# A change to a kernel

A Trainium2 kernel in raw Bass. Each change is traced through the code before it is run; then its result is given, and at the end why.

## The inputs

From the reference program:

~~~python
kernel_name = 'mk_xattn_seq_d1_seqx_r2_7c8501'
~~~

The reference program's inputs, by name, type and shape:

~~~text
x: float32 [8, 512, 1024]
ctx_2048: float32 [8, 512, 1024]
mask_Bx1x2048_bf1: bool [8, 1, 1024]
L0_xattn_Wq: float32 [512, 512]
L0_xattn_bq: float32 [512]
L0_xattn_Wk: float32 [512, 512]
L0_xattn_bk: float32 [512]
L0_xattn_Wv: float32 [512, 512]
L0_xattn_bv: float32 [512]
~~~

## The kernel

This version passes the check below. Parts that the changes do not touch are left out, as marked.

~~~python
from contextlib import ExitStack
import concourse.bass as bass
from concourse import mybir
F32 = mybir.dt.float32
F32R = mybir.dt.float32r
U8 = mybir.dt.uint8
ALU = mybir.AluOpType
ACT = mybir.ActivationFunctionType
AX_X = mybir.AxisListType.X
AX_XY = mybir.AxisListType.XY
P = 128
EPS = 1e-5
MASKED = 2.0 ** 127
def wait(eng, sem, value):
    if isinstance(value, int) and value <= 0:
        return
    eng.wait_ge(sem, value)
def settled_wait(eng, sem, value):
    wait(eng, sem, value)
    if not isinstance(value, int):
        eng.nop(nofuse=True)
class Maxima:
    HD = 32
    GH = P // HD
    QH = 512
    MASK_ROW, MAX_ROW, ROWS = 3 * HD, 3 * HD + 1, 3 * HD + 3
    JOBS = 16
    SUM_PAIR = 0
    HI, LO, MAX, HALVES = 0, 8, 16, 32
    def __init__(self, nc, ctx, T, scratch):
        GH = self.GH
        self.KT = T // P
        self.scratch = scratch
        self.nc = nc
        def sb(name, shape, dt):
            return ctx.enter_context(nc.sbuf_tensor(name, shape, dt))
        def psum(name, shape):
            return ctx.enter_context(nc.psum_tensor(name, shape, F32))
        def sem(name):
            return ctx.enter_context(nc.semaphore(name))
        self.q_sb = sb("q_sb", [P, GH, T], F32R)
        self.k_sb = sb("k_sb", [P, GH, T], F32R)
# ... lines 43 to 48 stand in the diff
        self.qk_in = [sem(f"qk_in{i}") for i in range(GH)]
        self.maxrow_in = [sem(f"maxrow_in{i}") for i in range(GH)]
        self.max_ready = sem("max_ready")
        self.max_taken = sem("max_taken")
        self.maxima_clear = sem("maxima_clear")
        self.parts_done = sem("parts_done")
# ... lines 55 to 60 stand in the diff
        pool.memset(self.q_sb[self.MASK_ROW:self.ROWS, :, :].bitcast(F32), 1.0).then_inc(self.ones_done, 1)
        pool.wait_ge(self.ones_done, 2)
        pool.memset(self.ones[:, :], 1.0).then_inc(self.ones_done, 1)
        pool.memset(self.maxima[:, :], 0.0).then_inc(self.maxima_clear, 1)
    def load_qk(self, sp, g, j):
        GH, HD = self.GH, self.HD
        q_hi, q_lo, k_hi, k_lo, v_t, mask_f, mask_b = self.scratch
        gg, s = g + j // GH, j % GH
        rows = bass.ds(gg * P + s * HD, HD)
        wait(sp, self.score_ready, self.JOBS * (4 * g + j - GH + 1))
        for part, (q_src, k_src) in enumerate(((q_hi, k_hi), (q_hi, k_lo), (q_lo, k_hi))):
            at = slice(part * HD, (part + 1) * HD)
            sp.dma_start(self.q_sb[at, s, :].bitcast(F32), q_src[rows, :]).then_inc(self.qk_in[s], 16)
            sp.dma_start(self.k_sb[at, s, :].bitcast(F32), k_src[rows, :]).then_inc(self.qk_in[s], 16)
        sp.dma_start(self.k_sb[self.MASK_ROW:self.MASK_ROW + 1, s, :].bitcast(F32),
                     mask_b[bass.ds(gg, 1), :]).then_inc(self.qk_in[s], 16)
    def load_maxrow(self, sp, g, j):
        s = j % self.GH
        sp.wait_ge(self.rows_done, 4 * g + j + 1)
        for b in range(P // self.HD):
            to = self.q_sb[self.MAX_ROW:self.ROWS, s, :].bitcast(F32).rearrange("a (n b c) -> a n b c", b=P // self.HD,
                                                                               c=self.HD)
            sp.dma_start(to[:, :, b, :], self.turned[b * self.HD:b * self.HD + 2 * self.KT, :]
                         ).then_inc(self.maxrow_in[s], 16)
    def max_job(self, pe, g, j, n):
# ... lines 86 to 88 left out
        wait(pe, self.max_taken, self.JOBS * head + n - 3)
        t, half = n // 2, n % 2
        cols = slice(half * self.QH, (half + 1) * self.QH)
        pe.matmul(self.qk_max[:, (t + 1) % 2, half, :], self.q_sb[0:self.MAX_ROW, s, t * P:(t + 1) * P],
                  self.k_sb[0:self.MAX_ROW, s, cols], start=True, stop=True).then_inc(self.max_ready, 1)
    def take_max(self, dve, g, j, n):
        head = 4 * g + j
        dve.wait_ge(self.max_ready, self.JOBS * head + n + 1)
        if n == 0:
            wait(dve, self.rows_done, head)
# ... lines 99 to 101 left out
    def take_rows(self, dve, g, j):
        head, KT = 4 * g + j, self.KT
        dve.wait_ge(self.max_taken, self.JOBS * (head + 1))
        halves = self.maxima[:, self.HALVES:self.HALVES + 2 * KT].rearrange("p (n o) -> p n o", o=2)
        dve.tensor_reduce(self.maxima[:, self.MAX:self.MAX + KT], halves, AX_X, ALU.max).then_inc(self.parts_done, 1)
        dve.tensor_reduce(self.maxima[:, self.HI:self.HI + KT].bitcast(F32R),
# ... lines 108 to 110 left out
        with self.nc.allow_low_precision(reason="the low part of a float32r pair"):
            dve.tensor_reduce(self.maxima[:, self.LO:self.LO + KT].bitcast(F32R),
                              self.maxima[:, 0:self.HD].rearrange("p (t n) -> p n t", n=KT)[:, :, 0:3:2],
                              AX_X, ALU.add, negate=True).then_inc(self.parts_done, 1)
        dve.wait_ge(self.parts_done, 3 * head + 3)
        if not (isinstance(head, int) and head == 0):
            last = j - 1
            dve.wait_ge(self.maxrow_in[last % self.GH], 64 * (g + last // self.GH + 1))
        dve.transpose(self.turned[:, :], self.maxima[:, 0:self.HD]).then_inc(self.rows_done, 1)
# ... lines 120 to 123 left out
def before_in_bank(i):
    at = i - 1
    while bank_of(at % TILES_PER_GROUP) != bank_of(i):
        at -= 1
    return at
def project(nc, x, kv, mask, wqT, bq, wkT, bk, wvT, bv, scratch, norm_ab, mx):
    B, C, T = x.shape
    CT = C // P
    TT = T // P
    HALF = 512
    NH = T // HALF
    HD = 32
    HEADS = C // HD
# ... lines 137 to 143 stand in the diff
        def sb(name, shape, dt):
            return ctx.enter_context(nc.sbuf_tensor(name, shape, dt))
        def sem(name):
            return ctx.enter_context(nc.semaphore(name))
        w_hi = sb("w_hi", [P, 3, CT, C], F32R)
        w_lo = sb("w_lo", [P, 3, CT, C], F32R)
        raw = sb("raw", [P, 4, T], F32)
        in_hi = sb("in_hi", [P, 2 * CT, T], F32R)
# ... lines 152 to 158 stand in the diff
        bqk = sb("bqk", [P, 2, CT], F32)
        bv_sb = sb("bv_sb", [P, C], F32)
        sum4 = sb("sum4", [P, CT], F32)
        sq4 = sb("sq4", [P, CT], F32)
        sums = sb("sums", [P, B * CT], F32)
        sqs = sb("sqs", [P, B * CT], F32)
        nval = sb("nval", [P, B], F32)
        rn = sb("rn", [P, B], F32)
        mean = sb("mean", [P, B * CT], F32)
# ... lines 168 to 178 stand in the diff
        raw_in = [sem(f"raw_in{i}") for i in range(4)]
        mask_in = sem("mask_in")
        hi_done = sem("hi_done")
        lo_done = sem("lo_done")
        mask_done = sem("mask_done")
        maskrow_done = sem("maskrow_done")
        nval_done = sem("nval_done")
        xm_done = sem("xm_done")
        sq_done = sem("sq_done")
        stat_done = sem("stat_done")
        mm_done = sem("mm_done")
# ... lines 190 to 196 stand in the diff
        block = ctx.enter_context(nc.Block())
        def over_batches(eng, body):
            body(0, first=True)
            with eng.Fori(1, B - 1) as b:
                body(b)
            body(B - 1, last=True)
        @block.sync
# ... lines 204 to 209 stand in the diff
            def load_kv(b, r):
                settled_wait(sp, lo_done, 8 * b + 1 + r)
                sp.wait_ge(xm_done, 4 * b + 1 + r)
                sp.dma_start(raw[:, r, :], channels(kv, b, r)).then_inc(raw_in[r], 16)
            def channels(src, b, r):
                if isinstance(b, int):
                    return src[b, r * P:(r + 1) * P, :]
                return src[bass.ds(b, 1), r * P:(r + 1) * P, :].rearrange("a p t -> (a p) t")
            def load_mask(b):
                settled_wait(sp, mask_done, b)
                row = mask[b] if isinstance(b, int) else mask[bass.ds(b, 1)].rearrange("a o t -> (a o) t")
                sp.dma_start(mask_u8[:, :], row.broadcast_to([P, T])).then_inc(mask_in, 16)
            def store_masks(b):
                sp.wait_ge(maskrow_done, b + 1)
                for g in range(CT):
                    sp.dma_start(mask_f[bass.ds(b * CT + g, 1), :], mask_sb[0:1, :]).then_inc(mask_stored, 16)
                    sp.dma_start(mask_b[bass.ds(b * CT + g, 1), :],
                                 mask_row.bitcast(F32)).then_inc(mask_stored, 16)
            def store(b, n, o):
                sp.wait_ge(evac_done, TPB * b + TILES * n + 2 * o + 2)
                rows = bass.ds(b * C + o * P, P)
                hi, lo = ((q_hi, q_lo), (k_hi, k_lo))[n]
                sp.dma_start(hi[rows, :], out_hi[:, o % 2, :].bitcast(F32)).then_inc(stored[o % 2], 16)
                sp.dma_start(lo[rows, :], out_lo[:, o % 2, :].bitcast(F32)).then_inc(stored[o % 2], 16)
            def store_v(b, part):
                sp.wait_ge(evac_done, TPB * b + 2 * TILES + (part + 1) * TT // 2)
                tiles = slice(part * TT // 2, (part + 1) * TT // 2)
                for g in range(CT):
# ... lines 238 to 247 stand in the diff
            load_w(1, wkT)
            load_w(2, wvT)
            def body(b, first=False, last=False):
                if last:
                    for s in stored:
                        sp.wait_ge(s, 4 * 32)
                    sp.wait_ge(mask_stored, B * CT * 32)
                    mx.load_qk(sp, 0, 0)
                for o in range(CT):
                    if first and o < 2:
                        load_kv(b, 2 * o)
                        load_kv(b, 2 * o + 1)
                    if first and o == 2:
                        store_masks(0)
                    if not last and o == 2:
                        load_mask(b + 1)
                    if not last and o == 3:
                        for r in range(CT):
                            load_x(b + 1, r)
                    store(b, 0, o)
                    if last and o < 2:
                        mx.load_qk(sp, 0, o + 1)
                for o in range(CT):
                    if not last and o == 3:
                        store_masks(b + 1)
                    store(b, 1, o)
                if last:
                    mx.load_maxrow(sp, 0, 0)
                else:
                    for r in range(CT):
                        load_kv(b + 1, r)
                for part in range(2):
                    store_v(b, part)
# ... lines 281 to 293 stand in the diff
            def part_hi(b, first, r):
                wait(act, mm_done, TPB * b - TPB + TILES if first == 0 else TPB * b)
                act.wait_ge(raw_in[r], 32 * b + (16 if first == 0 else 32))
                act.activation(in_hi[:, first + r, :], raw[:, r, :], ACT.Copy).then_inc(hi_done, 1)
            def square(b, r):
                act.wait_ge(xm_done, 4 * b + r + 1)
                if r == 0:
                    wait(act, stat_done, 2 * b)
                act.activation(xm[:, :], xm[:, :], ACT.Square, accum_out=sq4[:, r:r + 1]).then_inc(sq_done, 1)
            def evacuate_hi(b, n, i):
                o, half = i // NH, i % NH
                t = TILES * n + i
                act.wait_ge(mm_done, TPB * b + t + 1)
                if half == 0:
# ... lines 308 to 317 stand in the diff
                    if first and 1 <= i <= CT:
                        square(0, i - 1)
                    if first and i == CT - 1:
                        weight_hi(1)
                    if first and i in (CT, CT + 1):
                        part_hi(0, 4, 2 * (i - CT))
                        part_hi(0, 4, 2 * (i - CT) + 1)
                    if not first and i < CT:
# ... lines 326 to 335 stand in the diff
                else:
                    for r in range(CT):
                        square(b + 1, r)
# ... lines 339 to 353 stand in the diff
                dve.tensor_reduce(nval[:, bass.ds(b, 1)], mask_sb[:, :], AX_X, ALU.add).then_inc(nval_done, 1)
            def part_lo(b, first, r):
                dve.wait_ge(hi_done, 8 * b + first + r + 1)
                wait(dve, mm_done, TPB * b - TPB + TILES if first == 0 else TPB * b)
                dve.tensor_tensor(in_lo[:, first + r, :], raw[:, r, :], in_hi[:, first + r, :].bitcast(F32),
                                  ALU.subtract).then_inc(lo_done, 1)
            def times_mask(b, r):
                settled_wait(dve, sq_done, 4 * b + r)
                if r == 0:
                    wait(dve, stat_done, 2 * b)
                wait(dve, mask_done, b + 1)
                dve.tensor_tensor_reduce(xm[:, :], raw[:, r, :], mask_sb[:, :], 1.0, 0.0, ALU.mult,
                                         ALU.add, sum4[:, r:r + 1]).then_inc(xm_done, 1)
            def keep_sums(b):
                dve.wait_ge(xm_done, 4 * b + 4)
                dve.tensor_copy(sums[:, bass.ds(b * CT, CT)], sum4[:, :]).then_inc(stat_done, 1)
                settled_wait(dve, sq_done, 4 * b + 4)
                dve.tensor_copy(sqs[:, bass.ds(b * CT, CT)], sq4[:, :]).then_inc(stat_done, 1)
            def evacuate_lo(b, n, i):
                o, half = i // NH, i % NH
                t = TILES * n + i
                dve.wait_ge(outhi_done, 2 * TILES * b + t + 1)
                if half == 0:
                    wait(dve, stored[o % 2], 32 * (4 * b + 2 * n + o // 2))
                cols = slice(half * HALF, (half + 1) * HALF)
                dve.scalar_tensor_tensor(out_lo[:, o % 2, cols], ps[t % BANKS][:, :], bqk[:, n, o:o + 1],
                                         out_hi[:, o % 2, cols].bitcast(F32), ALU.add,
                                         ALU.subtract).then_inc(evac_done, 1)
            def evacuate_v(b, i):
                t = 2 * TILES + i
                settled_wait(dve, mm_done, TPB * b + t + 1)
                wait(dve, v_stored, 32 * CT * b)
                dve.tensor_tensor(v_sb[:, :, i, :], ps[t % BANKS][:, :].rearrange("p (h d) -> p h d", d=HD),
                                  bv_sb[:, :].rearrange("p (h d) -> p h d", d=HD),
                                  ALU.add).then_inc(evac_done, 1)
            def norm():
                dve.wait_ge(stat_done, 2 * B)
                dve.wait_ge(nval_done, B)
                dve.reciprocal(rn[:, :], nval[:, :]).then_inc(chain, 1)
                dve.wait_ge(chain, 1)
                by_batch = rn[:, :].rearrange("p (b o) -> p b o", o=1).broadcast_to([P, B, CT])
# ... lines 395 to 401 left out
                dve.tensor_tensor(sqs[:, :], var[:, :], mean2[:, :], ALU.subtract).then_inc(root, 1)
# ... lines 403 to 408 left out
                                         ALU.mult).then_inc(chain, 1)
                dve.wait_ge(chain, 7)
            def first_heads(t):
                if t == MAX0:
                    dve.wait_ge(mx.maxima_clear, 1)
                if MAX0 <= t < MAX0 + mx.KT:
                    for n in (2 * (t - MAX0), 2 * (t - MAX0) + 1):
                        mx.take_max(dve, 0, 0, n)
                if t == ROWS0:
                    mx.take_rows(dve, 0, 0)
                if t == ROWS1:
                    mx.take_rows(dve, 0, 1)
                if MAX1 <= t < MAX1 + mx.KT:
# ... lines 422 to 431 stand in the diff
                    evacuate_lo(b, 0, i)
                    if first and i < CT:
                        times_mask(0, i)
                    if first and i == CT - 1:
                        weight_lo(1)
                    if first and i in (CT, CT + 1):
                        part_lo(0, 4, 2 * (i - CT))
                        part_lo(0, 4, 2 * (i - CT) + 1)
                    if not first and i < CT:
                        part_lo(b, 4, i)
                    if last:
                        first_heads(i)
                if first:
# ... lines 445 to 451 stand in the diff
                    if not last and i == CT:
                        take_mask(b + 1)
                    if last:
                        first_heads(TILES + i)
                for i in range(TT):
                    evacuate_v(b, i)
                    if not last and i < CT:
                        times_mask(b + 1, i)
                    if not last and i == CT:
                        keep_sums(b + 1)
                    if last:
                        first_heads(2 * TILES + i)
                    if last and i == CT:
# ... lines 465 to 467 left out
        def _(pe):
            def products(b, t, pairs):
                wait(pe, evac_done, TPB * b + t - BANKS + 1)
                for n, (lhsT, rhs) in enumerate(pairs):
                    mm = pe.matmul(ps[t % BANKS][:, :], lhsT, rhs, start=(n == 0), stop=(n == len(pairs) - 1))
                mm.then_inc(mm_done, 1)
            def parts(a_hi, a_lo, b_hi, b_lo):
                return [(a_hi, b_hi), (a_hi, b_lo), (a_lo, b_hi)]
            def first_heads(t):
                if t == MAX0:
                    pe.wait_ge(mx.ones_done, 3)
                if MAX0 <= t < MAX0 + mx.KT:
                    for n in (2 * (t - MAX0), 2 * (t - MAX0) + 1):
                        mx.max_job(pe, 0, 0, n)
                if MAX1 <= t < MAX1 + mx.KT:
                    for n in (2 * (t - MAX1), 2 * (t - MAX1) + 1):
# ... lines 484 to 493 stand in the diff
                        for c in range(CT):
                            pairs += parts(w_hi[:, n, c, out], w_lo[:, n, c, out],
                                           in_hi[:, 4 * n + c, cols], in_lo[:, 4 * n + c, cols])
                        products(b, TILES * n + i, pairs)
# ... lines 498 to 504 stand in the diff
                    for c in range(CT):
                        pairs += parts(in_hi[:, 4 + c, rows], in_lo[:, 4 + c, rows],
                                       w_hi[:, 2, c, :], w_lo[:, 2, c, :])
                    products(b, 2 * TILES + i, pairs)
                    if last:
                        first_heads(2 * TILES + i)
            over_batches(pe, body)
def attend(nc, x, out, scratch, sum_rows, recip_rows, norm_ab, mx):
    B, C, T = x.shape
    HD, GH, QH, JOBS, ROWS = mx.HD, mx.GH, mx.QH, mx.JOBS, mx.ROWS
    NG = B * C // P
    KT = T // P
    TILES = ((0, 1, 2, 3), (4, 5, 6, 7))
    PHASES = len(TILES)
    SCALE = float(HD) ** -0.5
    assert GH == 4 and KT == 8 and T == 2 * QH and JOBS == 2 * KT
# ... lines 521 to 523 left out
    with ExitStack() as ctx:
        def sb(name, shape, dt):
            return ctx.enter_context(nc.sbuf_tensor(name, shape, dt))
        def psum(name, shape):
            return ctx.enter_context(nc.psum_tensor(name, shape, F32))
        def sem(name):
            return ctx.enter_context(nc.semaphore(name))
        v_sb = sb("v_sb_", [P, GH, KT * HD], F32)
        vv_sb = sb("vv_sb", [P, GH, KT, 2 * HD], F32)
        probs = sb("probs", [P, 2, KT, T], F32)
# ... lines 534 to 549 left out
        table = sb("table", [P, 1], F32)
        recip_c = sb("recip_c", [P, T // HD], F32)
        score = psum("score", [P, 3, QH])
        q_sb, k_sb, qk_max, pv, ones = mx.q_sb, mx.k_sb, mx.qk_max, mx.pv, mx.ones
        max_taken, score_ready, pv_taken, maxrow_in = mx.max_taken, mx.score_ready, mx.pv_taken, mx.maxrow_in
# ... lines 555 to 577 left out
        table_back = sem("table_back")
# ... lines 579 to 605 left out
        HEADS = GH * NG
# ... lines 607 to 614 left out
        def exists(f):
            return not isinstance(f, int) or f >= 0
# ... lines 617 to 625 left out
        def halves():
            return [slice(h * QH, (h + 1) * QH) for h in range(2)]
        @block.sync
        def _(sp):
            def load_v(g, j):
                gg, s = g + j // GH, j % GH
                wait(sp, vsq_ready, 2 * (4 * g + j - GH + 1))
                sp.dma_start(v_sb[:, s, :], v_t[bass.ds(gg * P, P), s * KT * HD:(s + 1) * KT * HD]
                             ).then_inc(v_in[s], 16)
            def regroup(f):
                wait(sp, scaled, 2 * f)
                for j in range(GH):
                    settled_wait(sp, pv_taken, 4 * f + j + 1)
                    for n, cols in enumerate(halves()):
                        for dst, at in ((mean_raw, 2 * n), (sq_raw, 2 * n + 1)):
                            sp.dma_start(dst[j * HD:(j + 1) * HD, cols], pv_sb[at * HD:(at + 1) * HD, j, :]
                                         ).then_inc(regrouped[j], 16)
            def sums_to_queries(f):
                sp.wait_ge(sums_taken, 2 * f + 2)
                sp.dma_start(sum_rows[bass.ds(f * GH, GH), :], sum_sb[0:P:HD, :]).then_inc(sums_stored, 16)
                sp.wait_ge(sums_stored, 16 * (f + 1))
                wait(sp, recipm_done, f)
# ... lines 648 to 651 left out
            def recip_to_channels(f):
# ... lines 653 to 655 left out
                settled_wait(sp, recip_stored, 16 * (f + 1))
                wait(sp, scaled, 2 * f)
                for h in range(GH):
                    sp.dma_start(recip[h * HD:(h + 1) * HD, :],
                                 recip_rows[bass.ds(f * GH + h, 1), :].broadcast_to([HD, T])
                                 ).then_inc(recip_in, 16)
            def load_x(f):
                wait(sp, out_stored, 16 * f)
                sp.dma_start(x_sb, x_rows[bass.ds(f * P, P), :]).then_inc(x_in, 16)
            def load_last():
                sp.wait_ge(score_ready, TILES_PER_GROUP * LAST + 2 * KT)
                sp.dma_start(mask_last, mask_f[LAST:LAST + 1, :].broadcast_to([P, T])).then_inc(mask_last_in, 16)
                sp.wait_ge(first_added, 2 * (4 * LAST + ALONE + 1))
                sp.wait_ge(pv_done, PHASES * (4 * LAST + ALONE + 1))
                sp.dma_start(x_last, x_rows[LAST * P:(LAST + 1) * P, :]).then_inc(x_last_in, 16)
            def store_last(half):
                cols = halves()[half]
                sp.wait_ge(last_out, half + 1)
                sp.dma_start(out_rows[LAST * P:(LAST + 1) * P, cols], x_last[:, cols]).then_inc(last_stored, 16)
# ... lines 675 to 680 stand in the diff
                for j in range(GH):
                    if has_head(g, j + 1):
                        mx.load_maxrow(sp, g, j + 1)
                    if has_head(g, j + 3):
                        mx.load_qk(sp, g, j + 3)
                        load_v(g, j + 3)
                    if j == 0 and exists(g - 1):
                        regroup(g - 1)
                    if j == 1 and exists(g - 1):
                        sums_to_queries(g - 1)
                    if j == 2 and exists(g - 1):
                        recip_to_channels(g - 1)
                    if j == 3 and exists(g - 2):
                        store_out(g - 2)
                    if j == 3 and exists(g - 1):
                        load_x(g - 1)
# ... lines 697 to 706 left out
        def _(pe):
            def scores(g, j, kt, half):
                if kt == 0 and half == 0:
                    pe.wait_ge(maxrow_in[j], 64 * (g + 1))
                i = 2 * KT * j + 2 * kt + half
                n = i % TILES_PER_PHASE
                if is_last(g) and j >= ALONE:
                    if n == 3:
                        pe.wait_ge(max_taken, JOBS * HEADS)
                    pe.wait_ge(probs_ready, TILES_PER_GROUP * g + (i - 5 if n == 7 else i - n))
                else:
                    wait(pe, probs_ready, TILES_PER_GROUP * g + before_in_bank(i) + 1)
                pe.matmul(score_at(g, j, i), k_sb[0:ROWS, j, kt * P:(kt + 1) * P],
                          q_sb[0:ROWS, j, halves()[half]], start=True, stop=True).then_inc(score_ready, 1)
            def products(g, j, p):
                head = 4 * g + j
                pe.wait_ge(probs_ready, 2 * KT * head + 2 * TILES[p][-1] + 2)
                if p == 0:
                    pe.wait_ge(vsq_ready, 2 * (head + 1))
                    wait(pe, pv_taken, head)
                for kt in TILES[p]:
                    for half, cols in enumerate(halves()):
                        mm = pe.matmul(pv[64 * half:64 * half + 64, :], vv_sb[:, j, kt, :],
                                       probs[:, j % 2, kt, cols], start=(kt == 0), stop=(kt == KT - 1))
                mm.then_inc(pv_done, 1)
            def sums(f, jobs):
                late = (GH - LATE) if is_last(f) else 0
                pe.wait_ge(totalled, 4 * f + 4 - late)
                wait(pe, late_total, late)
                pe.wait_ge(max_taken, jobs)
                for half, cols in enumerate(halves()):
                    for h in range(GH):
                        mm = pe.matmul(qk_max[h * HD:(h + 1) * HD, mx.SUM_PAIR, half, :], ones[:, :],
                                       added[:, h, cols], start=True, stop=True)
                    mm.then_inc(sums_ready, 1)
            def body(g):
                for j in range(GH):
                    head = 4 * g + j
                    for p in range(PHASES):
                        for n in range(2 * TILES[p][0], 2 * TILES[p][-1] + 2):
                            if n == 2 and j == 1 and exists(g - 1):
                                pe.wait_ge(sums_taken, 2 * g)
                            if has_head(g, j + 2):
                                mx.max_job(pe, g, j + 2, n)
# ... lines 751 to 755 left out
                        elif exists(g - 1):
                            products(g - 1, GH - 1, PHASES - 1)
                        if j == 0 and p == PHASES - 1 and exists(g - 1):
# ... lines 759 to 761 left out
            sums(LAST, JOBS * HEADS)
        @block.scalar
        def _(act):
            def square_v(g, j):
                s = j % GH
                act.wait_ge(v_in[s], 16 * (g + j // GH + 1))
                wait(act, pv_done, PHASES * (4 * g + j - GH + 1))
                v = v_sb[:, s, :].rearrange("p (k d) -> p k d", d=HD)
                act.activation(vv_sb[:, s, :, 0:HD], v, ACT.Copy).then_inc(vsq_ready, 1)
                act.activation(vv_sb[:, s, :, HD:2 * HD], v, ACT.Square).then_inc(vsq_ready, 1)
            def exp(g, j, kt):
                head = 4 * g + j
                if kt == 0:
                    wait(act, pv_done, PHASES * (head - 1))
                    late = head - 1 - (4 * LAST + LATE) if is_last(g) else 0
                    wait(act, totalled, head - 1 - max(late, 0))
                    wait(act, late_total, late)
                for half, cols in enumerate(halves()):
                    i = 2 * KT * j + 2 * kt + half
                    act.wait_ge(score_ready, TILES_PER_GROUP * g + i + 1)
                    act.activation(probs[:, j % 2, kt, cols], score_at(g, j, i), ACT.Exp, scale=SCALE
                                   ).then_inc(probs_ready, 1)
            def take_pv(g, j):
                act.wait_ge(pv_done, PHASES * (4 * g + j + 1))
                wait(act, regrouped[j], 64 * g)
                act.activation(pv_sb[:, j, :], pv[:, :], ACT.Copy).then_inc(pv_taken, 1)
            def take_sums(f):
                wait(act, sums_stored, 16 * f)
                for half, cols in enumerate(halves()):
                    act.wait_ge(sums_ready, 2 * f + half + 1)
                    act.activation(sum_sb[:, cols], qk_max[:, mx.SUM_PAIR, half, :], ACT.Copy
                                   ).then_inc(sums_taken, 1)
            def mean_squared(f):
                act.wait_ge(scaled, 2 * f + 2)
                wait(act, prod_done, 2 * f)
# ... lines 797 to 805 left out
            def root(f):
                act.wait_ge(relu_done, f + 1)
                act.activation(std, sq[:, :], ACT.Sqrt).then_inc(std_done, 1)
                if not (isinstance(f, int) and f == LAST - 1):
                    act.activation(table[:, :], ones[:, 0:1], ACT.Exp).then_inc(table_back, 1)
            def normalise_last():
                act.wait_ge(x_last_in, 16)
                act.activation(x_last, x_last, ACT.Identity, bias=norm_ab[:, 1, LAST:LAST + 1],
                               scale=norm_ab[:, 0, LAST:LAST + 1]).then_inc(x_last_done, 1)
            def mean_squared_last(half):
                cols = halves()[half]
                act.wait_ge(last_mean, half + 1)
                act.wait_ge(prod_done, 2 * LAST)
                act.activation(std[:, cols], mean[:, cols], ACT.Square).then_inc(last_meansq, 1)
            def root_last(half):
                cols = halves()[half]
                act.wait_ge(last_var, half + 1)
# ... lines 823 to 834 stand in the diff
                            mean_squared(g - 1)
                        if p == 0 and has_head(g, j + 1):
                            square_v(g, j + 1)
                        if p == 0 and j:
                            take_pv(g, j - 1)
                        if p == 0 and not j and exists(g - 1):
                            take_pv(g - 1, GH - 1)
                        if p == 1 and j == 0 and exists(g - 2):
                            normalise(g - 2)
                            relu(g - 2)
                        if p == 1 and j == 0 and exists(g - 1):
                            take_sums(g - 1)
                        if p == 1 and j == 1 and exists(g - 2):
# ... lines 848 to 861 left out
        def _(dve):
            def add_first(g, j, half):
                head = 4 * g + j
                cols = halves()[half]
                dve.wait_ge(probs_ready, 2 * KT * head + 6)
                late = head - 1 - (4 * LAST + LATE) if is_last(g) else 0
                if half == 0:
                    wait(dve, totalled, head - 1 - max(late, 0))
                dve.tensor_reduce(first3[:, j % 2, cols], probs[:, j % 2, 0:3, cols].rearrange("p k q -> p q k"),
                                  AX_X, ALU.add).then_inc(first_added, 1)
            def add_late(j):
                head = 4 * LAST + j
                dve.wait_ge(sums_ready, 2 * LAST)
                dve.wait_ge(probs_ready, 2 * KT * head + 10)
                dve.tensor_tensor(added[:, j, :], probs[:, j % 2, 3, :], probs[:, j % 2, 4, :], ALU.add
                                  ).then_inc(late_added, 1)
                for n, kt in enumerate((5, 6, 7)):
                    dve.wait_ge(probs_ready, 2 * KT * head + 2 * kt + 2)
# ... lines 880 to 886 left out
            def invert(f):
                settled_wait(dve, sums_in, 32 * (f + 1))
                wait(dve, recipm_done, f)
                dve.reciprocal(recip_mask[:, 0, :, :], sum_c[:, :, :]).then_inc(recip_done, 1)
                settled_wait(dve, recip_done, f + 1)
                wait(dve, recip_stored, 16 * f)
                dve.tensor_reduce(recip_m[:, :, :], recip_mask[:, :, :, :].rearrange("p n h e -> p h e n"),
                                  AX_X, ALU.mult).then_inc(recipm_done, 1)
            def take_ab(f):
                wait(dve, xn_done, f)
# ... lines 897 to 905 left out
            def variance(f):
                dve.wait_ge(meansq_done, f + 1)
                dve.tensor_tensor(sq[:, :], sq[:, :], std, ALU.subtract).then_inc(var_done, 1)
            def by_query(t, half):
                return t[:, halves()[half]].rearrange("p (c f) -> p c f", f=HD)[:, :, 0]
# ... lines 911 to 915 left out
            def turn_sums(half):
                cols = halves()[half]
                dve.wait_ge(sums_taken, 2 * LAST + half + 1)
                dve.wait_ge(totalled, 4 * LAST + ALONE + 1)
                dve.transpose(sums_turn[:, cols], sum_sb[:, cols]).then_inc(sums_turned, 1)
            def invert_last(half):
                per = QH // HD
# ... lines 923 to 925 left out
            def mask_recip(half):
                per = QH // HD
                at = slice(half * per, (half + 1) * per)
                def blocks(t):
                    return t[:, halves()[half]].rearrange("p (c f) -> p c f", f=HD)
                dve.wait_ge(last_recip, half + 1)
                dve.wait_ge(mask_turned, 1)
                spread = recip_c[:, at].rearrange("p (c o) -> p c o", o=1).broadcast_to([P, per, HD])
                dve.tensor_tensor(blocks(recip_spread), blocks(mask_turn), spread, ALU.mult).then_inc(last_masked, 1)
            def turn_recip(half):
                cols = halves()[half]
                dve.wait_ge(last_masked, half + 1)
                dve.transpose(recip[:, cols], recip_spread[:, cols]).then_inc(recip_turned, 1)
            def mean_last(half):
                cols = halves()[half]
                dve.wait_ge(recip_turned, half + 1)
                dve.tensor_tensor(mean[:, cols], mean_raw[:, cols], recip[:, cols], ALU.mult).then_inc(last_mean, 1)
            def square_last(half):
                cols = halves()[half]
                dve.tensor_tensor(sq[:, cols], sq_raw[:, cols], recip[:, cols], ALU.mult).then_inc(last_sq, 1)
            def variance_last(half):
                cols = halves()[half]
                dve.wait_ge(last_sq, half + 1)
                dve.wait_ge(last_meansq, half + 1)
                dve.tensor_tensor(sq[:, cols], sq[:, cols], std[:, cols], ALU.subtract).then_inc(last_var, 1)
            def times_std_last(half):
                cols = halves()[half]
                dve.wait_ge(last_std, half + 1)
                dve.wait_ge(x_last_done, 1)
                dve.tensor_tensor(x_last[:, cols], x_last[:, cols], std[:, cols], ALU.mult).then_inc(last_prod, 1)
            def plus_mean_last(half):
                cols = halves()[half]
                dve.wait_ge(last_prod, half + 1)
                dve.tensor_tensor(x_last[:, cols], x_last[:, cols], mean[:, cols], ALU.add).then_inc(last_out, 1)
            def body(g):
                for j in range(GH):
                    for p in range(PHASES):
                        if has_head(g, j + 2):
                            for n in range(2 * TILES[p][0], 2 * TILES[p][-1] + 2):
                                mx.take_max(dve, g, j + 2, n)
                            if p == PHASES - 1:
                                mx.take_rows(dve, g, j + 2)
# ... lines 968 to 972 left out
                        if j == 2 and p == 0 and exists(g - 1):
# ... lines 974 to 1000 left out
        def _(pool):
            def add_last(g, j, n):
                head, kt = 4 * g + j, n + 4
                pool.wait_ge(probs_ready, 2 * KT * head + 2 * kt + 2)
                if n == 0:
                    wait(pool, totalled, head)
# ... lines 1007 to 1012 left out
            def total(g, j):
# ... lines 1014 to 1016 left out
                if j == 0:
                    wait(pool, sums_ready, 2 * g)
                pool.tensor_tensor(added[:, j, :], last5[:, :], first3[:, j % 2, :], ALU.add).then_inc(totalled, 1)
            def divide(f):
# ... lines 1021 to 1023 left out
                wait(pool, out_done, 2 * f)
                pool.tensor_tensor(mean, mean_raw[:, :], recip[:, :], ALU.mult).then_inc(scaled, 1)
                pool.tensor_tensor(sq[:, :], sq_raw[:, :], recip[:, :], ALU.mult).then_inc(scaled, 1)
            def variance(f):
                pool.wait_ge(meansq_done, f + 1)
                pool.tensor_tensor(sq[:, :], sq[:, :], std, ALU.subtract).then_inc(var_done, 1)
# ... lines 1030 to 1036 left out
            def body(g):
                for j in range(GH):
                    late = is_last(g) and j >= LATE
                    if j == 0 and exists(g - 1):
# ... lines 1041 to 1047 left out
                    if j == 0 and exists(g - 2):
                        variance(g - 2)
                    if j == 2 and exists(g - 2):
                        times_std(g - 2)
                        plus_mean(g - 2)
                    if j == 3 and exists(g - 1) and not is_last(g):
# ... lines 1054 to 1060 left out
def cross_attention(nc, x, kv, mask, wqT, bq, wkT, bk, wvT, bv, out):
    B, C, T = x.shape
    groups = B * C // P
    def dram(name, shape):
        return nc.dram_tensor(name, shape, F32, kind="Internal").ap()
    scratch = [dram(n, (B * C, T)) for n in ("q_hi", "q_lo", "k_hi", "k_lo", "v_rows")]
# ... lines 1067 to 1069 left out
    with ExitStack() as ctx:
        norm_ab = ctx.enter_context(nc.sbuf_tensor("norm_ab", [P, 2, groups], F32))
        mx = Maxima(nc, ctx, T, scratch)
        project(nc, x, kv, mask, wqT, bq, wkT, bk, wvT, bv, scratch, norm_ab, mx)
        attend(nc, x, out, scratch, sum_rows, recip_rows, norm_ab, mx)
# ... lines 1075 to 1096 left out
~~~

## The check

Each version is built for the chip and then run in the instruction-level simulator with its race detector on. The run must end, and the outputs must be finite and agree with the reference within bounds. A version can fail by a data race, a semaphore race, a deadlock, NaN or inf, wrong values, a read of memory that it has not written, or a refusal by the build. The simulator fills memory that was never written with NaN and refuses most reads of bytes that still belong to an earlier tile.

## Change 1, to the kernel above

~~~diff
--- before.py
+++ after.py
@@ -43,6 +43,7 @@
         self.maxima = sb("maxima", [P, self.HALVES + 2 * self.KT], F32)
         self.turned = sb("turned", [P, self.HD], F32)
         self.ones = sb("ones", [P, self.HD], F32)
+        self.v_rows = sb("v_sb", [P, self.KT * P * GH], F32)
         self.qk_max = psum("qk_max", [P, 2, 2, self.QH])
         self.pv = psum("pv", [P, self.QH])
         self.ones_done = sem("ones_done")
@@ -55,6 +56,7 @@
         self.rows_done = sem("rows_done")
         self.score_ready = sem("score_ready")
         self.pv_taken = sem("pv_taken")
+        self.v_stored = sem("v_stored")
     def constants(self, pool):
         pool.memset(self.k_sb[self.MASK_ROW:self.ROWS, :, :].bitcast(F32), 1.0).then_inc(self.ones_done, 1)
         pool.wait_ge(self.ones_done, 1)
@@ -137,7 +139,7 @@
     BANKS = 3
     TILES = CT * NH
     TPB = 2 * TILES + TT
-    MAX0, ROWS0, MAX1, ROWS1 = 2, 11, 12, 21
+    MAX0, ROWS0, MAX1, ROWS1 = 3, 11, 12, 21
     assert TPB % BANKS == 0 and CT == 4 and NH == 2
     q_hi, q_lo, k_hi, k_lo, v_t, mask_f, mask_b = scratch
     with ExitStack() as ctx:
@@ -152,7 +154,7 @@
         in_lo = sb("in_lo", [P, 2 * CT, T], F32R)
         out_hi = sb("out_hi", [P, 2, T], F32R)
         out_lo = sb("out_lo", [P, 2, T], F32R)
-        v_sb = sb("v_sb", [P, HEADS, TT, HD], F32)
+        v_sb = mx.v_rows[:, :].rearrange("p (h t d) -> p h t d", t=TT, d=HD)
         xm = sb("xm", [P, T], F32)
         mask_u8 = sb("mask_u8", [P, T], U8)
         mask_sb = sb("mask_sb", [P, T], F32)
@@ -168,11 +170,17 @@
         mean2 = sb("mean2", [P, B * CT], F32)
         var = sb("var", [P, B * CT], F32)
         mask_row = mx.k_sb[mx.MASK_ROW:mx.MASK_ROW + 1, mx.GH - 1, :]
-        v_flat = v_sb[:, :, :, :].rearrange("p h t d -> p (h t d)")
+        v_flat = mx.v_rows
         w_raw = [out_hi[:, :, :].bitcast(F32).rearrange("p s (c o) -> p (s c) o", o=C)]
         w_raw += [v_flat[:, i * CT * C:(i + 1) * CT * C].rearrange("p (c o) -> p c o", o=C) for i in range(2)]
         ps = [ctx.enter_context(nc.psum_tensor(f"proj{i}", [P, HALF], F32)) for i in range(BANKS)]
         w_in = [sem(f"w_in{i}") for i in range(3)]
+        wq_in = [sem(f"wq_in{o}") for o in range(CT)]
+        half_in = [sem(f"half_in{r}") for r in range(CT)]
+        wq_hi_done = sem("wq_hi_done")
+        wq_lo_done = sem("wq_lo_done")
+        first_hi = sem("first_hi")
+        first_lo = sem("first_lo")
         w_hi_done = sem("w_hi_done")
         w_lo_done = sem("w_lo_done")
         consts_in = sem("consts_in")
@@ -190,7 +198,7 @@
         outhi_done = sem("outhi_done")
         evac_done = sem("evac_done")
         stored = [sem(f"stored{i}") for i in range(2)]
-        v_stored = sem("v_stored")
+        v_stored = mx.v_stored
         mask_stored = sem("mask_stored")
         chain = sem("chain")
         root = sem("root")
@@ -204,6 +212,14 @@
         def _(sp):
             def load_w(j, w):
                 sp.dma_start(w_raw[j], w.rearrange("(c p) o -> p c o", p=P)).then_inc(w_in[j], 16)
+            def load_wq(o):
+                cols = slice(o * P, (o + 1) * P)
+                sp.dma_start(w_raw[0][:, :, cols], wqT[:, cols].rearrange("(c p) o -> p c o", p=P)
+                             ).then_inc(wq_in[o], 16)
+            def load_first_x(r, half):
+                cols = slice(half * HALF, (half + 1) * HALF)
+                sp.dma_start(raw[:, r, cols], x[0, r * P:(r + 1) * P, cols]
+                             ).then_inc((half_in, raw_in)[half][r], 16)
             def load_x(b, r):
                 wait(sp, lo_done, 8 * b - 3 + r)
                 sp.dma_start(raw[:, r, :], channels(x, b, r)).then_inc(raw_in[r], 16)
@@ -238,10 +254,13 @@
                     sp.dma_start(v_t[bass.ds(b * C + g * P, P), :].rearrange(
                                      "p (h t d) -> p h t d", h=4, d=HD)[:, :, tiles, :],
                                  v_sb[:, 4 * g:4 * g + 4, tiles, :]).then_inc(v_stored, 16)
+            load_wq(0)
+            for half in range(NH):
+                for r in range(CT):
+                    load_first_x(r, half)
+            for o in range(1, CT):
+                load_wq(o)
             load_mask(0)
-            load_w(0, wqT)
-            for r in range(CT):
-                load_x(0, r)
             sp.dma_start(bqk[:, 0, :], bq).then_inc(consts_in, 16)
             sp.dma_start(bqk[:, 1, :], bk).then_inc(consts_in, 16)
             sp.dma_start(bv_sb[:, :], bv.rearrange("(a o) -> a o", a=1).broadcast_to([P, C])).then_inc(consts_in, 16)
@@ -281,13 +300,25 @@
             over_batches(sp, body)
             for s in stored:
                 sp.wait_ge(s, B * 4 * 32)
-            sp.wait_ge(v_stored, B * CT * 32)
             sp.wait_ge(mask_stored, B * CT * 32)
         @block.gpsimd
         def _(pool):
             mx.constants(pool)
         @block.scalar
         def _(act):
+            def query_weight_hi(o):
+                cols = slice(o * P, (o + 1) * P)
+                act.wait_ge(wq_in[o], 16)
+                act.activation(w_hi[:, 0, :, cols], w_raw[0][:, :, cols], ACT.Copy).then_inc(wq_hi_done, 1)
+            def first_part_hi(r, half):
+                cols = slice(half * HALF, (half + 1) * HALF)
+                act.wait_ge((half_in, raw_in)[half][r], 16)
+                act.activation(in_hi[:, r, cols], raw[:, r, cols], ACT.Copy).then_inc((first_hi, hi_done)[half], 1)
+            def cast_mask(b):
+                settled_wait(act, mask_in, 16 * b + 16)
+                settled_wait(act, mask_stored, 32 * CT * b)
+                wait(act, xm_done, 4 * b)
+                act.activation(mask_sb[:, :], mask_u8[:, :], ACT.Copy).then_inc(mask_done, 1)
             def weight_hi(j):
                 act.wait_ge(w_in[j], 16)
                 act.activation(w_hi[:, j, :, :], w_raw[j], ACT.Copy).then_inc(w_hi_done, 1)
@@ -308,10 +339,15 @@
                     wait(act, stored[o % 2], 32 * (4 * b + 2 * n + o // 2))
                 act.activation(out_hi[:, o % 2, half * HALF:(half + 1) * HALF], ps[t % BANKS][:, :],
                                ACT.Identity, bias=bqk[:, n, o:o + 1]).then_inc(outhi_done, 1)
-            weight_hi(0)
-            for r in range(CT):
-                part_hi(0, 0, r)
+            query_weight_hi(0)
+            for half in range(NH):
+                for r in range(CT):
+                    first_part_hi(r, half)
+            for o in range(1, CT):
+                query_weight_hi(o)
+            cast_mask(0)
             act.wait_ge(consts_in, 48)
+            act.wait_ge(wq_lo_done, CT)
             def body(b, first=False, last=False):
                 for i in range(TILES):
                     evacuate_hi(b, 0, i)
@@ -326,10 +362,12 @@
                         part_hi(b, 4, i)
                 for i in range(TILES):
                     evacuate_hi(b, 1, i)
-                    if first and i == CT:
+                    if first and i == 0:
                         weight_hi(2)
                     if not last and i < CT:
                         part_hi(b + 1, 0, i)
+                    if not last and i == CT:
+                        cast_mask(b + 1)
                 if last:
                     act.wait_ge(chain, 5)
                     act.activation(mean2[:, :], var[:, :], ACT.Sqrt).then_inc(root, 1)
@@ -339,15 +377,22 @@
             over_batches(act, body)
         @block.vector
         def _(dve):
+            def query_weight_lo(o):
+                cols = slice(o * P, (o + 1) * P)
+                dve.wait_ge(wq_hi_done, o + 1)
+                dve.tensor_tensor(w_lo[:, 0, :, cols], w_raw[0][:, :, cols], w_hi[:, 0, :, cols].bitcast(F32),
+                                  ALU.subtract).then_inc(wq_lo_done, 1)
+            def first_part_lo(r, half):
+                cols = slice(half * HALF, (half + 1) * HALF)
+                dve.wait_ge((first_hi, hi_done)[half], r + 1)
+                dve.tensor_tensor(in_lo[:, r, cols], raw[:, r, cols], in_hi[:, r, cols].bitcast(F32),
+                                  ALU.subtract).then_inc((first_lo, lo_done)[half], 1)
             def weight_lo(j):
-                dve.wait_ge(w_hi_done, j + 1)
+                dve.wait_ge(w_hi_done, j)
                 dve.tensor_tensor(w_lo[:, j, :, :], w_raw[j], w_hi[:, j, :, :].bitcast(F32),
                                   ALU.subtract).then_inc(w_lo_done, 1)
             def take_mask(b):
-                settled_wait(dve, mask_in, 16 * b + 16)
                 settled_wait(dve, mask_stored, 32 * CT * b)
-                wait(dve, xm_done, 4 * b)
-                dve.tensor_copy(mask_sb[:, :], mask_u8[:, :]).then_inc(mask_done, 1)
                 dve.wait_ge(mask_done, b + 1)
                 dve.tensor_scalar(mask_row, mask_sb[mx.MASK_ROW:mx.MASK_ROW + 1, :], MASKED, -MASKED, ALU.mult,
                                   ALU.add).then_inc(maskrow_done, 1)
@@ -422,10 +467,13 @@
                     for n in (2 * (t - MAX1), 2 * (t - MAX1) + 1):
                         mx.take_max(dve, 0, 1, n)
             dve.wait_ge(mx.ones_done, 1)
+            query_weight_lo(0)
+            for half in range(NH):
+                for r in range(CT):
+                    first_part_lo(r, half)
+            for o in range(1, CT):
+                query_weight_lo(o)
             take_mask(0)
-            weight_lo(0)
-            for r in range(CT):
-                part_lo(0, 0, r)
             dve.wait_ge(consts_in, 48)
             def body(b, first=False, last=False):
                 for i in range(TILES):
@@ -445,7 +493,7 @@
                     keep_sums(0)
                 for i in range(TILES):
                     evacuate_lo(b, 1, i)
-                    if first and i == CT + 2:
+                    if first and i == 1:
                         weight_lo(2)
                     if not last and i < CT:
                         part_lo(b + 1, 0, i)
@@ -484,10 +532,15 @@
                         mx.max_job(pe, 0, 1, n)
             def body(b, first=False, last=False):
                 for n in range(2):
-                    if first:
-                        pe.wait_ge(w_lo_done, n + 1)
-                    pe.wait_ge(lo_done, 8 * b + 4 + 4 * n)
+                    if first and n:
+                        pe.wait_ge(w_lo_done, 1)
+                    if not first or n:
+                        pe.wait_ge(lo_done, 8 * b + 4 + 4 * n)
                     for i in range(TILES):
+                        if first and n == 0 and i < NH:
+                            pe.wait_ge((first_lo, lo_done)[i], CT)
+                        if first and n == 0 and i % NH == 0:
+                            pe.wait_ge(wq_lo_done, i // NH + 1)
                         out = slice((i // NH) * P, (i // NH + 1) * P)
                         cols = slice((i % NH) * HALF, (i % NH + 1) * HALF)
                         pairs = []
@@ -498,7 +551,7 @@
                         if last:
                             first_heads(TILES * n + i)
                 if first:
-                    pe.wait_ge(w_lo_done, 3)
+                    pe.wait_ge(w_lo_done, 2)
                 for i in range(TT):
                     rows = slice(i * P, (i + 1) * P)
                     pairs = []
@@ -675,6 +728,7 @@
             def store_out(f):
                 sp.wait_ge(out_done, 2 * f + 2)
                 sp.dma_start(out_rows[bass.ds(f * P, P), :], x_sb).then_inc(out_stored, 16)
+            sp.wait_ge(mx.v_stored, B * (C // P) * 32)
             for j in range(3):
                 load_v(0, j)
             def body(g):
@@ -823,12 +877,14 @@
                 act.activation(sq[:, cols], sq[:, cols], ACT.Relu).then_inc(last_relu, 1)
                 act.wait_ge(last_relu, half + 1)
                 act.activation(std[:, cols], sq[:, cols], ACT.Sqrt).then_inc(last_std, 1)
-            square_v(0, 0)
+            act.activation(table[:, :], ones[:, 0:1], ACT.Exp).then_inc(table_back, 1)
             def body(g):
                 for j in range(GH):
                     for p in range(PHASES):
                         for kt in TILES[p]:
                             exp(g, j, kt)
+                        if p == 0 and j == 0 and not exists(g - 1):
+                            square_v(g, 0)
                         if p == 0 and j == 0 and exists(g - 2):
                             mean_squared(g - 2)
                         if p == 0 and j == 3 and is_last(g):
~~~

### Trace

**Step 1, hunks in order.**
- Maxima: adds SBUF tensor `v_rows` (name "v_sb", KT*P*GH floats) and semaphore `v_stored`, both in the outer stack.
- `MAX0` goes from 2 to 3.
- `v_sb` and `v_flat` become views of `mx.v_rows`.
- New semaphores: `wq_in`, `half_in`, `wq_hi_done`, `wq_lo_done`, `first_hi`, `first_lo`. `v_stored` is now `mx.v_stored`.
- sync: `load_wq` in 128-column blocks, `load_first_x` in halves, and `load_mask(0)` after both. The final `v_stored` wait goes.
- scalar: query weights by block, x by halves, `cast_mask` writing `mask_sb`, a `wq_lo_done` wait, and `weight_hi(2)` earlier.
- vector: matching low parts, `weight_lo` waits `j`, `take_mask` loses the cast, `weight_lo(2)` earlier.
- tensor: new first-batch waits.
- attend: `v_stored` wait before `load_v`, a `table` Exp at the start, `square_v(0,0)` after the first exps.

**Step 2, v_rows shape and lifetime.** 8*128*4 = 4096 floats, and the view needs HEADS*TT*HD = 16*8*32 = 4096. The two raw weights take 2*4*512 = 4096. The attend tensor is "v_sb_", so names differ. In project the allocation only changes place. In attend 16 KiB more stays live; lines 534 to 549 are left out, so that total cannot be formed. Visible there are q, k and v_rows at 16 KiB each, `probs` at 64, `vv_sb` at 8 and `v_sb_` at 4, which is 124 KiB against roughly 208. The remainder is unseen and no refusal follows from it.

**Step 3, v_stored across blocks.** Each batch issues two parts by CT = 4 DMAs of 16, so 128 = CT*32. The new wait is `B * (C // P) * 32`, the same total. It stands on sync ahead of every `load_v`, the only printed reader of `v_t`. The stores' source, `v_rows`, outlives project, so nothing in attend is allocated over it. The semaphore also lives in the outer stack. The other final waits, `stored` and `mask_stored`, remain.

**Step 4, query weight loads.** `w_raw[0]` is [P,4,512] over `out_hi`; each `load_wq(o)` fills [P,4,128] with its own semaphore. Scalar waits `wq_in[o]` at 16 and increments `wq_hi_done`; vector waits o+1, subtracts, and increments `wq_lo_done`. Both engines take the blocks in order 0, then 1 to 3. Can `evacuate_hi(0,0,0)` overwrite `out_hi` while vector still reads block 3? `act.wait_ge(wq_lo_done, CT)` precedes the body, so all four subtractions are complete.

**Step 5, halves of x.** Half 0 goes to `half_in[r]`, half 1 to `raw_in[r]`, which reaches 16 as the later `32 * b + 32` arithmetic for kv expects. `first_hi` ends at 4, `hi_done` at 4, `first_lo` at 4, `lo_done` at 4. `part_lo(0,4,0)` waits `hi_done` 5, which is right. Tensor tile 0 (columns 0 to 511, block 0) waits `first_lo` 4 and `wq_lo_done` 1. Tile 1 waits `lo_done` 4. Tiles 2, 4, 6 wait `wq_lo_done` 2, 3, 4. Each tile therefore has every c for its columns, high parts included through vector's waits.

**Step 6, does load_kv overwrite raw too early?** `load_kv(0,0)` waits `lo_done` 1, which names only half 1, and `xm_done` 1. That `xm_done` comes from `times_mask(0,0)` after `evacuate_lo(0,0,0)`, which waits `outhi_done` 1, which follows `mm_done` 1, which follows `first_lo` 4. Half 0's reads are thus ordered by semaphores, not only by queue order.

**Step 7, remaining weights.** `weight_hi(1)` makes `w_hi_done` 1 and `weight_hi(2)` makes it 2; `weight_lo(j)` waits 1 and 2. Tensor waits `w_lo_done` 1 before n = 1 and 2 before V. `weight_hi(2)` at scalar i = 0 needs only `w_in[2]`, issued before the body. Vector's i = 1 wait follows it. `evacuate_v(0,0)` overwrites `v_rows` only after `mm_done` of a V tile, which follows `w_lo_done` 2.

**Step 8, mask on scalar, progress.** `cast_mask(0)` waits `mask_in` 16; the zero waits vanish. Vector reaches `take_mask(0)` after its own low parts, and scalar waits `wq_lo_done` 4 after the cast, so there is no cycle. In batch 0, `cast_mask(1)` needs `mask_in` 32, `mask_stored` 128 and `xm_done` 4. Sync issues `store_masks(0)` and `load_mask(1)` at o = 2 of n = 0; `times_mask(0,0..3)` also run in n = 0. In a middle batch b, `xm_done` 4b+4 came from the V phase of b-1 and `mask_stored` 128(b+1) from `store_masks(b)`. Vector waits `mask_done` b+2 after `evacuate_lo(b,1,4)`, whose scalar partner precedes the cast. The last batch casts nothing. `store_masks(b+1)` needs `maskrow_done` b+2, after this cast, so its increments cannot meet the `mask_stored` wait.

**Step 9, mask on scalar, data.** Readers of the old `mask_sb` are the row write and the `mask_f` stores (both through `mask_stored`), the products (`xm_done` 4b) and the `nval` reduction. No wait names `nval_done`. Is the reduction finished? It precedes the batch's `times_mask` on vector, whose `xm_done` scalar awaits. The Trainium skill's PSUM page calls the VectorE queue strict FIFO, and its VectorE page says the next op does not start until the pipe empties. A reader that drained before a later op began cannot be overtaken by a write waiting on that later op. New readers wait `mask_done`; `mask_u8` is reloaded only after `mask_done`. A u8 SBUF input with an fp32 SBUF output is an ordinary Copy.

**Step 10, MAX0 = 3.** Jobs for head 0 occupy t = 3 to 10, `ROWS0` is 11, and `MAX1` covers 12 to 19, with `ROWS1` 21. At t = 5 job n = 4 waits `max_taken` 1, which vector gives at its t = 3. `load_maxrow(0,0)` still finds `rows_done` 1 from t = 11.

**Step 11, attend scalar.** The `table` Exp reads `ones`, memset in project's gpsimd section, whose `ones_done` 3 tensor awaited before the max jobs that vector and the finishing block depend on. `table` is written in full. It raises `table_back` by 1; no printed line waits on that semaphore, and 848 to 861 are left out. `square_v(0,0)` now follows `exp(0,0,0..3)`. Those exps need scores only, not V. Tensor's `products(0,0,0)` waits `vsq_ready` 2; `load_v(0,3)` waits 0. The increments keep order: head 0, then head 1. For g a register, `exists` returns True, so the call is not repeated.

**Step 12, weighing.** No printed fault stands. The riskiest new access is the cross-engine overwrite of `mask_sb`, closed by `wait(act, xm_done, 4 * b)` with vector order. Residual doubts are the unseen attend space and a hidden use of `table_back`. The forecast is a pass.

Verdict before the run: it passes the check (chance of passing: 80 in 100).

### Result

The version passed the check.

## Why change 1 passed

A near version failed with a semaphore race:

~~~text
SemaphoreRace: Activation (I-438) waits for semaphore $127 raw_in0 >= 16, which can be met by SP (I-53) (incremented it to 16) and also by SP (I-57) (incremented it to 32): on hardware the wait may pass after either.
~~~

From that version to this one:

~~~diff
--- before.py
+++ after.py
@@ -176,4 +176,6 @@
         ps = [ctx.enter_context(nc.psum_tensor(f"proj{i}", [P, HALF], F32)) for i in range(BANKS)]
         w_in = [sem(f"w_in{i}") for i in range(3)]
+        wq_in = [sem(f"wq_in{o}") for o in range(CT)]
+        half_in = [sem(f"half_in{r}") for r in range(CT)]
         wq_hi_done = sem("wq_hi_done")
         wq_lo_done = sem("wq_lo_done")
@@ -214,8 +216,9 @@
                 cols = slice(o * P, (o + 1) * P)
                 sp.dma_start(w_raw[0][:, :, cols], wqT[:, cols].rearrange("(c p) o -> p c o", p=P)
-                             ).then_inc(w_in[0], 16)
+                             ).then_inc(wq_in[o], 16)
             def load_first_x(r, half):
                 cols = slice(half * HALF, (half + 1) * HALF)
-                sp.dma_start(raw[:, r, cols], x[0, r * P:(r + 1) * P, cols]).then_inc(raw_in[r], 16)
+                sp.dma_start(raw[:, r, cols], x[0, r * P:(r + 1) * P, cols]
+                             ).then_inc((half_in, raw_in)[half][r], 16)
             def load_x(b, r):
                 wait(sp, lo_done, 8 * b - 3 + r)
@@ -306,9 +309,9 @@
             def query_weight_hi(o):
                 cols = slice(o * P, (o + 1) * P)
-                act.wait_ge(w_in[0], 16 * (o + 1))
+                act.wait_ge(wq_in[o], 16)
                 act.activation(w_hi[:, 0, :, cols], w_raw[0][:, :, cols], ACT.Copy).then_inc(wq_hi_done, 1)
             def first_part_hi(r, half):
                 cols = slice(half * HALF, (half + 1) * HALF)
-                act.wait_ge(raw_in[r], 16 * (half + 1))
+                act.wait_ge((half_in, raw_in)[half][r], 16)
                 act.activation(in_hi[:, r, cols], raw[:, r, cols], ACT.Copy).then_inc((first_hi, hi_done)[half], 1)
             def cast_mask(b):
@@ -322,5 +325,5 @@
             def part_hi(b, first, r):
                 wait(act, mm_done, TPB * b - TPB + TILES if first == 0 else TPB * b)
-                act.wait_ge(raw_in[r], 32 * b + (32 if first == 0 else 48))
+                act.wait_ge(raw_in[r], 32 * b + (16 if first == 0 else 32))
                 act.activation(in_hi[:, first + r, :], raw[:, r, :], ACT.Copy).then_inc(hi_done, 1)
             def square(b, r):
~~~

The likeliest break was in the split first loads. Each `raw[:, r, :]` now arrives by two DMAs, and `wqT` by four, while scalar starts on one piece as soon as it lands. The version holds because each DMA that may be in flight beside its siblings has its own semaphore: `).then_inc((half_in, raw_in)[half][r], 16)` with `act.wait_ge((half_in, raw_in)[half][r], 16)`, and `wq_in[o]` with `act.wait_ge(wq_in[o], 16)`.

The near version put both halves on `raw_in[r]` and waited `16 * (half + 1)`. Both DMAs were issued from SP with no wait between them, so the message reports that `raw_in0 >= 16` can be met by I-53 or by I-57: likely half 0 and half 1 of row 0. The query weights had the same form on `w_in[0]`, `16 * (o + 1)`; the message does not name it.

The rule stands in the message and in the Trainium skill's DMA page: two DMAs in flight that share a semaphore let one's early engine completions fill the other's count. On a chip the near version could cast a half not yet landed (not run). With only half 1 on `raw_in[r]`, `part_hi` goes back to `32 * b + (16 if first == 0 else 32)`, and later loads are separated by `lo_done` and `xm_done`.

The trace in hindsight. Steps 4 and 5 decided it: "each `load_wq(o)` fills [P,4,128] with its own semaphore", and half 0 on `half_in[r]`, half 1 on `raw_in[r]`. They give the counts but never say that sharing one semaphore would be the fault, and step 12 ranks the `mask_sb` overwrite as riskiest instead.

Step 9's "No wait names `nval_done`" is false as written. `norm` has `dve.wait_ge(nval_done, B)`; what is true is that no wait of `cast_mask` names it. The counts hold: 4096 floats, 128 per batch on `v_stored`, `hi_done` 5 for `part_lo(0,4,0)`, `w_lo_done` 1 and 2.

Step 2's space total and step 11's `table_back` rested on left-out lines; the pass settles both for the build and the simulator. Step 9 closes the `nval` read by Vector's queue and drain order, but leaves out that page's exception, that a next op which is not held starts earlier; the pass shows the checker raised nothing there, not the chip.

To carry over. When one load is split into several DMAs issued without waits between them, check that each piece a consumer awaits separately has its own semaphore, and recount later thresholds on any semaphore kept.
